# A change to a kernel

A Trainium2 kernel in raw Bass. Each change is traced through the code before it is run; then its result is given, and at the end why.

## The inputs

From the reference program:

~~~python
kernel_name = 'mk_adj_preln_d4_adj_r2_86c03c'
~~~

The reference program's inputs, by name, type and shape:

~~~text
x: float32 [4096, 64]
adj: float32 [4096, 4096]
L0_gnn_t: float32 [1]
L1_gnn_weight: float32 [64, 64]
L2_gnn_W: float32 [64, 64]
L2_gnn_b: float32 [64]
L3_gnn_W_gat: float32 [64, 64]
L3_gnn_a_gat: float32 [128, 1]
L3_gnn_w_ih_e: float32 [192, 128]
L3_gnn_w_hh_e: float32 [192, 64]
L3_gnn_b_ih_e: float32 [192]
L3_gnn_b_hh_e: float32 [192]
L3_gnn_w_ih_n: float32 [192, 64]
L3_gnn_w_hh_n: float32 [192, 64]
L3_gnn_b_ih_n: float32 [192]
L3_gnn_b_hh_n: float32 [192]
~~~

## The kernel

This version passes the check below. Parts that the changes do not touch are left out, as marked.

~~~python
from contextlib import ExitStack
import numpy as np
import concourse.bass as bass
from concourse import mybir
F32 = mybir.dt.float32
F32R = mybir.dt.float32r
BF16 = mybir.dt.bfloat16
ALU = mybir.AluOpType
ACT = mybir.ActivationFunctionType
AX_X = mybir.AxisListType.X
P = 128
EPS = 1e-5
F_CONST, B_CONST, R_CONST = 1.0, 0.1, 0.01
ALPHA = 0.2
NEG_INF = -9000000000000000.0
ABSENT = -3.0e38
def gnn_stack(nc, x, adj, bd1, w2s, b2, wgat_t2, a2, wih_n_t, b_in, we1, we2, haug, out):
    N, D = x.shape
    RT = N // P
    IT = 4
    BLK = IT * P
    NB = N // BLK
    NQ = 4
    QC = N // NQ
    NT = N // P
    NS = NT // 2
    SQ = NS // NQ
    G3 = 3 * D
    EV = G3 + 2
    GT = 4
    NG = NT // GT
    NSLOT = 4
    turned_dram = nc.dram_tensor("turned_adj", (NB, NG, P, GT * BLK), F32, kind="Internal").ap()
    turned_chunks = turned_dram.rearrange("b (q g) p n -> b q p g n", q=NQ)
    adj_blocks = adj.rearrange("(b t p) j -> b p t j", t=IT, p=P)
    x_rows = x.rearrange("(t p) d -> p t d", p=P)
    out_rows = out.rearrange("(b t p) d -> b p t d", t=IT, p=P)
    with ExitStack() as ctx:
        def sb(name, shape, dt=F32):
            return ctx.enter_context(nc.sbuf_tensor(name, shape, dt))
        def sem(name):
            return ctx.enter_context(nc.semaphore(name))
        PS = ctx.enter_context(nc.psum_tensor("PS", [P, 8, 512], F32))
        TURN, ACC_A, ACC_P, ACC_M, ACC_N, TAIL, TAIL2 = 0, 2, 3, 4, 5, 6, 7
        G4 = PS[:, 4:8, :]
        U4 = PS[:, 0:2, 0:2 * G3].rearrange("p b (h g) -> p b h g", h=2)
        G1, U1 = PS[:, 6:7, :], PS[:, 0, :]
        WIDE = 1
        nat = sb("nat", [P, NQ, IT, QC])
        chunk = nat[:].rearrange("p q t (k n) -> p q (t k) n", n=BLK)
        spill = sb("spill", [P, NSLOT * GT * BLK])
        groups = spill[:].rearrange("p (g k n) -> p g k n", g=NSLOT, k=GT)
        H3T = spill[0:D, 0:N]
# ... lines 54 to 57 left out
        X = sb("X", [P, RT, D])
        H_buf = sb("H_buf", [P, RT * 2 * D])
        H01 = H_buf[:].rearrange("p (t d) -> p t d", t=RT)
        H3 = H_buf[:, 0:RT * D].rearrange("p (t d) -> p t d", t=RT)
        RH, PN, NN, OO = (H_buf[:, RT * D + k * 2 * IT * D:RT * D + (k + 1) * 2 * IT * D]
                          .rearrange("p (k t d) -> p k t d", k=2, t=IT) for k in range(4))
        H2 = sb("H2", [P, RT, D])
        H3HL = sb("H3HL", [P, RT, 2 * D], F32R)
# ... lines 66 to 71 left out
        b2_sb = sb("b2_sb", [P, D])
# ... lines 73 to 83 left out
        LG = 8
        xc = sb("xc", [P, LG, D])
        sq = sb("sq", [P, LG, D])
        st = sb("st", [P, 5, LG])
        hrow = sb("hrow", [P, IT, D])
        wrow = sb("wrow", [P, IT, D])
# ... lines 90 to 100 left out
        V = sb("V", [P, IT, 3])
        E = sb("E", [P, IT, 3])
        sm = sb("sm", [P, 4, IT])
        row_term = sb("row_term", [P, 2, IT])
        pr = sb("pr", [P, IT, 2])
        T1 = sb("T1", [P, IT, G3])
        TH = sb("TH", [P, 2, IT, 2 * D])
# ... lines 108 to 110 left out
        nat_loaded = [sem(f"nat_loaded{i}") for i in range(NQ)]
# ... lines 112 to 115 left out
        turned = sem("turned")
        spilled = [sem(f"spilled{i}") for i in range(NSLOT)]
        step_used = sem("step_used")
        even_out = sem("even_out")
        odd_out = sem("odd_out")
        signs_done = sem("signs_done")
        above_done = sem("above_done")
# ... lines 123 to 127 left out
        var_ready = sem("var_ready")
        std_ready = sem("std_ready")
        h_ready = sem("h_ready")
        tail_ready = sem("tail_ready")
        rows_ready = sem("rows_ready")
        hT_made = sem("hT_made")
        hT_saved = sem("hT_saved")
# ... lines 135 to 150 left out
        block = ctx.enter_context(nc.Block())
        def over_blocks(eng, body, last_apart):
            body(0, True, False)
            with eng.Fori(1, NB - 1 if last_apart else NB) as b:
                body(b, False, False)
            if last_apart:
                body(NB - 1, False, True)
        def either_way(eng, pass3):
            eng.wait_ge(any_below_ready, 1)
            some = eng.value_load(any_below[0:1, 0:1], min_val=0, max_val=1)
            with eng.If(some != 0):
                pass3(True)
            with eng.Else():
                pass3(False)
        def sums_saved(b, below):
            return 2 * NB + b * (4 if below else 2)
        def group_free(eng, b, g):
            if not (isinstance(b, int) and b == 0 and g < NSLOT):
                eng.wait_ge(spilled[g % NSLOT], 16 * (b * (NG // NSLOT) + g // NSLOT))
        def all_spilled(eng):
            for k in range(NSLOT):
                eng.wait_ge(spilled[k], 16 * (NG // NSLOT) * NB)
        @block.sync
        def _(sp):
            for g in range(RT // LG):
                sp.dma_start(X[:, g * LG:(g + 1) * LG, :], x_rows[:, g * LG:(g + 1) * LG, :]).then_inc(x_loaded[g], 16)
            sp.dma_start(bd1_sb[:], bd1).then_inc(bd1_loaded, 16)
            def load_adj(b, q):
                sp.dma_start(nat[:, q, :, :], adj_blocks[b, :, :, q * QC:(q + 1) * QC]).then_inc(nat_loaded[q], 16)
            def spill_group(b, g):
                sp.wait_ge(even_out, b * NS + (g + 1) * GT // 2)
                sp.wait_ge(odd_out, b * NS + (g + 1) * GT // 2)
                sp.dma_start(turned_dram[b, g], spill[:, (g % NSLOT) * GT * BLK:(g % NSLOT + 1) * GT * BLK])\
                  .then_inc(spilled[g % NSLOT], 16)
            def load_turned(b, q):
                sp.dma_start(chunk[:, q, :, :].rearrange("p (g k) n -> p g (k n)", k=GT),
                             turned_chunks[b, q]).then_inc(nat_loaded[q], 16)
            for q in range(NQ):
                load_adj(0, q)
            with sp.Fori(1, NB) as b:
                for q in range(NQ):
                    spill_group(b - 1, 2 * q)
                    spill_group(b - 1, 2 * q + 1)
                    sp.wait_ge(turned, (b - 1) * NT + (q + 1) * 2 * SQ + 4)
                    load_adj(b, q)
            for g in range(NG):
                spill_group(NB - 1, g)
            for k in range(NSLOT):
                sp.wait_ge(spilled[k], 16 * (NG // NSLOT) * (NB - 1))
            sp.wait_ge(turned, NB * NT)
            sp.wait_ge(signs_done, NB * NQ * IT)
            sp.wait_ge(above_done, NB * NQ * IT)
            for q in range(NQ):
                load_turned(0, q)
            all_spilled(sp)
            for p in (1, 2):
                if p == 2:
                    for q in range(NQ):
                        sp.wait_ge(step_used, (NB - 1) * NS + (q + 1) * SQ)
                        load_turned(0, q)
                with sp.Fori(1, NB) as b:
                    for q in range(NQ):
                        sp.wait_ge(step_used, ((p - 1) * NB + b - 1) * NS + (q + 1) * SQ)
                        load_turned(b, q)
        @block.gpsimd
        def _(pool):
            nc.gpsimd.memset(ident[:], 0.0)
            pool.drain()
            nc.gpsimd.affine_select(out=ident[:], in_=ident[:], compare_op=ALU.not_equal, fill=1.0, base=0,
                                    pattern=[[-1, P]], channel_multiplier=1).then_inc(ident_made, 1)
            with nc.allow_non_contiguous_dma(reason="the diagonal"):
                loads = [(w2s_sb, w2s), (wg_sb, wgat_t2), (a2_sb, a2), (wn_sb, wih_n_t),
                         (we1_sb, we1), (we2_sb, we2), (haug_sb, haug),
                         (b2_sb, b2.to_broadcast([P, D])), (b_in_sb, b_in.to_broadcast([P, D]))]
                for dst, src in loads:
                    pool.dma_start(dst[:, 0:src.shape[1]], src).then_inc(w_loaded, 16)
                diag = bass.AP(tensor=adj.tensor, offset=adj.offset, ap=[[N + 1, P], [P * (N + 1), RT], [1, 1]])
                pool.dma_start(dN[:].rearrange("p (t o) -> p t o", o=1), diag).then_inc(w_loaded, 16)
            with pool.Fori(0, NB) as b:
                pool.wait_ge(out_ready, b * IT + IT)
                pool.dma_start(out_rows[b], X[:, bass.ds(b * IT, IT), :]).then_inc(stored, 16)
            pool.wait_ge(stored, 16 * NB)
        N_LOADS = 10
        @block.tensor
        def _(pe):
            def turn(b, s):
                if s % SQ == 0:
                    pe.wait_ge(nat_loaded[(s // SQ) % NQ], 16 * (b + s // NS + 1))
                for c in (2 * s, 2 * s + 1):
                    q, k = (c // (2 * SQ)) % NQ, c % (2 * SQ)
                    for it in range(IT):
                        ins = pe.transpose(PS[:, TURN + c % 2, it * P:(it + 1) * P],
                                           nat[:, q, it, k * P:(k + 1) * P], ident[:])
                    ins.then_inc(turned, 1)
            def products(p, b, s, below):
                cs = (2 * s, 2 * s + 1)
                for c in cs:
                    A = groups[:, (c // GT) % NSLOT, c % GT, :] if p == 0 else chunk[:, c // (2 * SQ), c % (2 * SQ), :]
                    if p == 0:
                        ins = pe.matmul(PS[:, ACC_A, :], H01[:, c, :], A, start=c == 0, stop=c == NT - 1)
                    else:
                        half = slice(D * (c % 2), D * (c % 2) + D)
                        ins = pe.matmul(PS[half, ACC_A, :], (H2, H3)[p - 1][:, c, :], A, start=c < 2, stop=c >= NT - 2)
                if p == 2:
                    if s == NS - 1:
                        ins.then_inc(sums_a, 1)
                    for c in cs if below else ():
                        half = slice(D * (c % 2), D * (c % 2) + D)
                        pe.matmul(PS[half, ACC_N, :], H3[:, c, :], low[:, c % 4, :], start=c < 2, stop=c >= NT - 2)
                    if s == 0 and not (isinstance(b, int) and b == 0):
                        pe.wait_ge(acc_saved, sums_saved(b, below))
                    for c in cs:
                        ins = pe.matmul(PS[:, ACC_P, :], H3HL[:, c, :], pos[:, c % 8, :], start=c == 0, stop=c == NT - 1)
                    for c in cs if below else ():
                        ins = pe.matmul(PS[:, ACC_M, :], H3HL[:, c, :], neg[:, c % 4, :], start=c == 0, stop=c == NT - 1)
                if p > 0:
                    ins.then_inc(step_used, 1)
                elif s == NS - 1:
                    ins.then_inc(acc_full, 1)
            def tail12(p, b):
                pe.wait_ge(acc_saved, p * NB + b + 1)
                for it in range(IT):
                    rows = saved[:, 0, it * P:(it + 1) * P]
                    w, n = ((bd1_sb, 2 * D), (w2s_sb, D))[p]
                    ins = pe.matmul(PS[:, TAIL, it * n:(it + 1) * n], rows, w[:], start=True, stop=True)
                ins.then_inc(tail_ready, 1)
            def turn_h3(b):
                for it in range(IT):
                    ins = pe.transpose(PS[0:D, TAIL2, it * P:(it + 1) * P], hrow[:, it, :], ident[:])
                ins.then_inc(hT_made, 1)
            def tail3(b, it, below):
                cols = slice(it * P, (it + 1) * P)
                if it == 0:
                    pe.wait_ge(acc_saved, sums_saved(b + 1, below))
                    pe.wait_ge(hT_block, b + 1)
                elif below:
                    pe.wait_ge(pn_ready, b * IT + it)
                G = G1[:, 0, :] if below else G4[:, it, :]
                U = U1[:, 0:G3] if below else U4[:, it // 2, it % 2, :]
                pe.matmul(G, hT[:, cols], haug_sb[:], start=True, stop=False, skip_group_check=True)
                pe.matmul(G[:, D:D + EV], saved[:, 1, cols], we1_sb[:], start=False, stop=not below, skip_group_check=True)
                if below:
                    pe.matmul(G[:, D:D + EV], saved[:, 2, cols], we2_sb[:], start=False, stop=True, skip_group_check=True)
                    pe.matmul(U1[:, G3:2 * G3], saved[:, 3, cols], v2_sb[:], start=True, stop=True)
                ins = pe.matmul(U, saved[:, 0, cols], v2_sb[:], start=True, stop=True)
                if below or it == IT - 1:
                    ins.then_inc(tail_ready, 1)
            def widen_diag(b):
                pe.wait_ge(diag_made, b + 1)
                pe.matmul(PS[0:D, WIDE, :], ones[:], diag_sq[:].rearrange("p t q -> p (t q)"),
                          start=True, stop=True).then_inc(diag_wide, 1)
            def pass_block(p, below=False):
                def body(b, first, last):
                    for s in range(NS):
                        if p == 0:
                            pe.wait_ge(even_out, b * NS + s + 1)
                            pe.wait_ge(odd_out, b * NS + s + 1)
                            if not (last and s == NS - 1):
                                turn(b, s + 1)
                        elif s % SQ == 0:
                            pe.wait_ge(nat_loaded[s // SQ], 16 * (p * NB + b + 1))
                        if p == 2 and s == 0:
                            widen_diag(b)
                        if s == 0 and not first:
                            pe.wait_ge(acc_saved, p * NB + b if p < 2 else sums_saved(b - 1, below) + (2 if below else 1))
                        if first and p == 0 and (2 * s) % LG == 0:
                            pe.wait_ge(h_ready, 2 * s // LG + 1)
                        if first and p > 0 and s == 0:
                            pe.wait_ge(rows_ready, p * NB)
                        if p == 2:
                            pe.wait_ge(masked, b * NS + s + 1)
                        if not first and p == 1 and s == 8:
                            pe.wait_ge(rows_ready, NB + b)
                        products(p, b, s, below)
                        if not first and p < 2 and s == 2:
                            tail12(p, b - 1)
                        if not first and p == 1 and s == 8:
                            turn_h3(b - 1)
                        if not first and p == 2 and s in ((1, 4, 7, 10) if below else (1, 2, 3, 4)):
                            tail3(b - 1, (s - 1) // (3 if below else 1), below)
                return body
            pe.wait_ge(ident_made, 1)
            pe.wait_ge(consts_made, 1)
# ... lines 334 to 336 left out
            pe.wait_ge(w_loaded, 16 * N_LOADS)
            pe.matmul(PS[:, TAIL2, 0:2], wg_sb[:], a2_sb[:], start=True, stop=True)
            pe.matmul(PS[:, TAIL2, 2:2 + G3], wg_sb[:], wn_sb[:], start=True, stop=True).then_inc(prod_made, 1)
            tail12(0, NB - 1)
            pe.wait_ge(below_counted, 1)
            pe.matmul(PS[0:1, TAIL2, 0:1], below_p[:], ones[:, 0:1], start=True, stop=True).then_inc(below_summed, 1)
            over_blocks(pe, pass_block(1), False)
            tail12(1, NB - 1)
            pe.wait_ge(rows_ready, 2 * NB)
            turn_h3(NB - 1)
            pe.wait_ge(hT_saved, NB)
            def pass3(below):
                over_blocks(pe, pass_block(2, below), False)
                for it in range(IT):
                    tail3(NB - 1, it, below)
            either_way(pe, pass3)
        @block.scalar
        def _(act):
            def out_even(b, s):
                g, k = divmod(2 * s, GT)
                act.wait_ge(turned, b * NT + 2 * s + 1)
                if k == 0:
                    group_free(act, b, g)
                nc.scalar.copy(groups[:, g % NSLOT, k, :], PS[:, TURN, :]).then_inc(even_out, 1)
            def count_signs(b, s, first):
                q, it = s // SQ, s % SQ
                act.drain()
                if s == 0 and not first:
                    act.wait_ge(counts_taken, b)
                nc.scalar.activation(junk_a[:], nat[:, q, it, :], ACT.Sign,
                                     accum_out=sgn_blk[:, it, q:q + 1]).then_inc(signs_done, 1)
            def save(p, b):
                act.wait_ge(*((acc_full, b + 1) if p == 0 else (step_used, (b + 1) * NS)))
                nc.scalar.copy(saved[:, 0, :], PS[:, ACC_A, :]).then_inc(acc_saved, 1)
            def deviations(n_before, tiles):
                act.wait_ge(var_ready, n_before + 1)
                nc.scalar.activation(st[:, 3, 0:tiles], st[:, 2, 0:tiles], ACT.Sqrt, bias=eps_sb[:],
                                     scale=1.0 / D).then_inc(std_ready, 1)
            def save_h3t(b):
                act.wait_ge(hT_made, b + 1)
                nc.scalar.copy(H3T[:, bass.ds(b * BLK, BLK)], PS[0:D, TAIL2, :]).then_inc(hT_saved, 1)
            def fetch_hT(b):
                nc.scalar.copy(hT[0:D, :], H3T[:, bass.ds(b * BLK, BLK)]).then_inc(hT_block, 1)
            def a1(u, G, n):
                act.wait_ge(v_ready, u + 1)
                nc.scalar.activation(E[:, 0:n, :], V[:, 0:n, :], ACT.Exp)
                nc.scalar.activation(TH[:, 0, 0:n, :], G[:, :, D:3 * D], ACT.Tanh, scale=0.5).then_inc(e_ready, 1)
            def a2_(u, U, n):
                act.wait_ge(p_ready, u + 1)
                for k in range(n):
                    src = U[:, 0:G3] if n == 1 else U[:, k // 2, k % 2, :]
                    ins = nc.scalar.activation(T1[:, k, :], src, ACT.Copy, scale=pr[:, k, 0:1])
                ins.then_inc(t_ready, 1)
            def a3(u, n):
                act.wait_ge(g_ready, u + 1)
                nc.scalar.activation(TH[:, 1, 0:n, :], T1[:, 0:n, 0:2 * D], ACT.Tanh, scale=0.5).then_inc(r_ready, 1)
            def a4(u, n):
                act.wait_ge(pn_ready, u + 1)
                nc.scalar.activation(NN[:, :, 0:n, :], PN[:, :, 0:n, :], ACT.Tanh).then_inc(n_ready, 1)
# ... lines 396 to 412 left out
            def pass_block(p, below=False):
                def body(b, first, last):
                    for s in range(NS):
                        if p == 0:
                            out_even(b, s)
                        if not first and s == 0 and p < 2:
                            save(p, b - 1)
                        if p == 0 and first and s // SQ + 1 < RT // LG and s % 2 == 0:
                            deviations(2 * (s // SQ + 1) + s % SQ // 2, LG)
                        if p == 0:
                            count_signs(b, s, first)
                        if not first and p < 2 and s == 5:
                            deviations(2 * (RT // LG) + p * NB + b - 1, IT)
                        if not first and p == 1 and s == 10:
                            save_h3t(b - 1)
                        if p == 2:
                            if not first:
                                tail3_step(b - 1, s, below)
                            if s == (NS - 2 if below else 9):
                                fetch_hT(b)
                return body
            act.wait_ge(consts_made, 1)
            for n in range(2):
                deviations(n, LG)
            over_blocks(act, pass_block(0), True)
            save(0, NB - 1)
            deviations(2 * (RT // LG) + NB - 1, IT)
            all_spilled(act)
            over_blocks(act, pass_block(1), False)
            save(1, NB - 1)
# ... lines 443 to 445 left out
            def pass3(below):
                over_blocks(act, pass_block(2, below), False)
                for s in range(NS):
                    tail3_step(NB - 1, s, below)
            either_way(act, pass3)
        @block.vector
        def _(dve):
            def wide(col, n):
                return col.rearrange("p (t o) -> p t o", o=1).to_broadcast([P, n, D])
            def norm_a(src, tiles):
                dve.tensor_reduce(st[:, 0, 0:tiles], src, AX_X, ALU.add)
                dve.drain()
                dve.tensor_scalar(st[:, 1, 0:tiles], st[:, 0, 0:tiles], 1.0 / D, None, ALU.mult)
                dve.drain()
                dve.tensor_tensor(xc[:, 0:tiles, :], src, wide(st[:, 1, 0:tiles], tiles), ALU.subtract)
                dve.drain()
                dve.tensor_tensor(sq[:, 0:tiles, :], xc[:, 0:tiles, :], xc[:, 0:tiles, :], ALU.mult)
                dve.drain()
                dve.tensor_reduce(st[:, 2, 0:tiles], sq[:, 0:tiles, :], AX_X, ALU.add).then_inc(var_ready, 1)
            def norm_b(dst, tiles, n_before):
                dve.wait_ge(std_ready, n_before + 1)
                dve.reciprocal(st[:, 4, 0:tiles], st[:, 3, 0:tiles])
                dve.drain()
                return dve.scalar_tensor_tensor(dst, xc[:, 0:tiles, :], 0.0, wide(st[:, 4, 0:tiles], tiles),
                                                ALU.max, ALU.mult)
            def out_odd(b, s):
                g, k = divmod(2 * s + 1, GT)
                dve.wait_ge(turned, b * NT + 2 * s + 2)
                if k == 1:
                    group_free(dve, b, g)
                dve.tensor_copy(groups[:, g % NSLOT, k, :], PS[:, TURN + 1, :]).then_inc(odd_out, 1)
            def count_above(b, s):
                q, it = s // SQ, s % SQ
                dve.drain()
                dve.tensor_scalar(junk_v[:], nat[:, q, it, :], 0.0, None, ALU.is_gt, ALU.add,
                                  accum_out=pos_blk[:, it, q:q + 1]).then_inc(above_done, 1)
            def take_counts(b):
                dve.drain()
                dve.wait_ge(signs_done, (b + 1) * NQ * IT)
                dve.tensor_reduce(sgn_n[:, bass.ds(b * IT, IT)], sgn_blk[:], AX_X, ALU.add)
                dve.tensor_reduce(pos_n[:, bass.ds(b * IT, IT)], pos_blk[:], AX_X, ALU.add).then_inc(counts_taken, 1)
            def tail1_a(b):
                t = bass.ds(b * IT, IT)
                dve.wait_ge(tail_ready, b + 1)
                Q = PS[:, TAIL, :].rearrange("p (t n) -> p t n", t=IT)
                dve.tensor_tensor(wrow[:], Q[:, :, 0:D], H01[:, t, 0:D], ALU.mult)
                dve.tensor_tensor(X[:, t, :], X[:, t, :], Q[:, :, D:2 * D], ALU.add)
                dve.drain()
                dve.tensor_reduce(row_term[:, 0, :], wrow[:], AX_X, ALU.add)
                dve.drain()
                dve.tensor_scalar(row_term[:, 1, :], row_term[:, 0, :], -R_CONST, F_CONST, ALU.mult, ALU.add)
                dve.drain()
                dve.tensor_tensor(X[:, t, :], X[:, t, :], wide(row_term[:, 1, :], IT), ALU.add)
                dve.drain()
                norm_a(X[:, t, :], IT)
            def tail1_b(b):
                norm_b(H2[:, bass.ds(b * IT, IT), :], IT, 2 * (RT // LG) + b).then_inc(rows_ready, 1)
            def tail2_a(b):
                t = bass.ds(b * IT, IT)
                dve.wait_ge(tail_ready, NB + b + 1)
                Q = PS[:, TAIL, 0:IT * D].rearrange("p (t n) -> p t n", t=IT)
                dve.tensor_tensor(X[:, t, :], X[:, t, :], b2_sb[:].rearrange("p (o d) -> p o d", o=1).to_broadcast([P, IT, D]), ALU.add)
                dve.drain()
                dve.tensor_tensor(X[:, t, :], X[:, t, :], Q, ALU.add)
                dve.drain()
                norm_a(X[:, t, :], IT)
            def tail2_b(b):
                t = bass.ds(b * IT, IT)
                norm_b(hrow[:], IT, 2 * (RT // LG) + NB + b)
                dve.drain()
                dve.tensor_copy(H3[:, t, :], hrow[:])
                dve.tensor_copy(H3HL[:, t, 0:D], hrow[:])
                dve.drain()
                dve.tensor_tensor(H3HL[:, t, D:2 * D], hrow[:], H3HL[:, t, 0:D].bitcast(F32), ALU.subtract).then_inc(rows_ready, 1)
            def mask(b, s, below):
                b, s = b + s // NS, s % NS
                if s % SQ == 0:
                    dve.wait_ge(nat_loaded[s // SQ], 16 * (2 * NB + b + 1))
                dve.wait_ge(step_used, NB * NS + b * NS + s + 1 - (2 if below else 4))
                cs = (2 * s, 2 * s + 1)
                for c in cs:
                    A = chunk[:, c // (2 * SQ), c % (2 * SQ), :]
                    ins = dve.tensor_scalar(pos[:, c % 8, :], A, 0.0, None, ALU.is_gt)
                for c in cs if below else ():
                    A = chunk[:, c // (2 * SQ), c % (2 * SQ), :]
                    dve.tensor_scalar(neg[:, c % 4, :], A, 0.0, None, ALU.is_lt)
                    dve.tensor_scalar(low[:, c % 4, :], A, 0.0, None, ALU.min)
                if below:
                    dve.drain()
                for c in cs if below else ():
                    A = chunk[:, c // (2 * SQ), c % (2 * SQ), :]
                    ins = dve.tensor_scalar(A, A, 0.0, None, ALU.max)
                ins.then_inc(masked, 1)
            def make_diag(b):
                dve.tensor_tensor(diag_sq[:], ident[:].rearrange("p (o q) -> p o q", o=1).to_broadcast([P, IT, P]),
                                  dN[:, bass.ds(b * IT, IT)].rearrange("p (t o) -> p t o", o=1).to_broadcast([P, IT, P]),
                                  ALU.mult).then_inc(diag_made, 1)
            def own_terms(b, below):
                dve.drain()
                dve.wait_ge(diag_wide, b + 1)
                W = PS[0:D, WIDE, :]
                for k, op in ((0, ALU.max), (1, ALU.is_gt), (2, ALU.is_lt), (3, ALU.min))[:4 if below else 2]:
                    dve.scalar_tensor_tensor(own[0:D, k, :], W, 0.0, H3T[:, bass.ds(b * BLK, BLK)], op, ALU.mult)
            def save3(b, below):
                dve.drain()
                dve.wait_ge(sums_a, b + 1)
                for n, (k, bank) in enumerate(((0, ACC_A), (3, ACC_N), (1, ACC_P), (2, ACC_M)) if below
                                              else ((0, ACC_A), (1, ACC_P))):
                    if n == 1:
                        dve.wait_ge(step_used, (NB + b + 1) * NS)
                    dve.tensor_tensor(saved[:, k, :], PS[:, bank, :], own[:, k, :], ALU.subtract).then_inc(acc_saved, 1)
            def last_dim(ap, n, w):
                return ap.rearrange("p (t o) -> p t o", o=1).to_broadcast([P, n, w])
            def d1(u, t, G, n):
                dve.wait_ge(tail_ready, 2 * NB + u + 1)
                ev = G[:, :, 4 * D:4 * D + 2]
                dve.tensor_scalar(V[:, 0:n, 0:2], ev, ALPHA, None, ALU.mult)
# ... lines 563 to 569 left out
                dve.drain()
                dve.tensor_tensor(V[:, 0:n, :], V[:, 0:n, :], last_dim(sm[:, 0, 0:n], n, 3), ALU.subtract).then_inc(v_ready, 1)
            def d2(u, t, n):
                dve.wait_ge(e_ready, u + 1)
                dve.tensor_tensor(V[:, 0:n, :], E[:, 0:n, :], cnt[:, t, :], ALU.mult)
                dve.drain()
                dve.tensor_reduce(sm[:, 1, 0:n], V[:, 0:n, :], AX_X, ALU.add)
                dve.drain()
                dve.reciprocal(sm[:, 2, 0:n], sm[:, 1, 0:n])
                dve.drain()
                dve.tensor_tensor(pr[:, 0:n, :], E[:, 0:n, 0:2], last_dim(sm[:, 2, 0:n], n, 2), ALU.mult).then_inc(p_ready, 1)
            def d3(u, G, n, below):
                dve.wait_ge(t_ready, u + 1)
                if below:
                    dve.scalar_tensor_tensor(T1[:, 0, :], U1[:, G3:2 * G3], pr[:, 0, 1:2], T1[:, 0, :], ALU.mult, ALU.add)
                    dve.drain()
                dve.tensor_tensor(T1[:, 0:n, 0:2 * D], T1[:, 0:n, 0:2 * D], G[:, :, 6 * D:8 * D], ALU.add).then_inc(g_ready, 1)
                dve.tensor_tensor(T1[:, 0:n, 2 * D:G3], T1[:, 0:n, 2 * D:G3],
                                  b_in_sb[:].rearrange("p (o d) -> p o d", o=1).to_broadcast([P, n, D]), ALU.add)
            def d4(u, G, n):
                dve.wait_ge(r_ready, u + 1)
                for k, hn in ((0, G[:, :, 0:D]), (1, G[:, :, 5 * D:6 * D])):
                    dve.scalar_tensor_tensor(RH[:, k, 0:n, :], TH[:, k, 0:n, 0:D], 1.0, hn, ALU.add, ALU.mult)
                dve.drain()
                dve.scalar_tensor_tensor(PN[:, 1, 0:n, :], RH[:, 1, 0:n, :], 0.5, T1[:, 0:n, 2 * D:G3], ALU.mult, ALU.add)
                dve.scalar_tensor_tensor(PN[:, 0, 0:n, :], RH[:, 0, 0:n, :], 0.5, G[:, :, 3 * D:4 * D], ALU.mult, ALU.add)\
                    .then_inc(pn_ready, 1)
            def d5(u, t, n):
                dve.wait_ge(n_ready, u + 1)
                for k in range(2):
                    dve.tensor_tensor(OO[:, k, 0:n, :], H3[:, t, :], NN[:, k, 0:n, :], ALU.subtract)
                dve.drain()
                for k in range(2):
                    dve.scalar_tensor_tensor(OO[:, k, 0:n, :], TH[:, k, 0:n, D:2 * D], 1.0, OO[:, k, 0:n, :], ALU.add, ALU.mult)
            def d6(t, n):
                dve.drain()
                dve.tensor_tensor(OO[:, 0, 0:n, :], OO[:, 0, 0:n, :], OO[:, 1, 0:n, :], ALU.add)
                dve.tensor_tensor(NN[:, 0, 0:n, :], NN[:, 0, 0:n, :], NN[:, 1, 0:n, :], ALU.add)
                dve.drain()
                dve.scalar_tensor_tensor(RH[:, 0, 0:n, :], OO[:, 0, 0:n, :], 0.5, NN[:, 0, 0:n, :], ALU.mult, ALU.add)
                dve.drain()
                dve.tensor_tensor(RH[:, 1, 0:n, :], RH[:, 0, 0:n, :], last_dim(dN[:, t], n, D), ALU.mult)
                dve.drain()
                dve.tensor_tensor(X[:, t, :], X[:, t, :], RH[:, 1, 0:n, :], ALU.add).then_inc(out_ready, n)
            def tail3_step(b, s, below):
                if below:
# ... lines 616 to 628 left out
                if k == 2:
                    d4(u, G, n)
                if k == (2 if below else 3):
                    d5(u, t, n)
                if k == (2 if below else 4):
                    d6(t, n)
            def pass_block(p, below=False):
                def body(b, first, last):
                    for s in range(NS):
                        if p == 0:
                            out_odd(b, s)
                        if p == 0 and first and (g := s // SQ + 1) < RT // LG:
                            if s % SQ == 0:
                                first_norm(g)
                            if s % SQ == 2:
                                second_norm(g)
                        if p == 0:
                            count_above(b, s)
                            if s == NS - 1:
                                take_counts(b)
                        if p < 2 and not first and s == 3:
                            (tail1_a, tail2_a)[p](b - 1)
                        if p < 2 and not first and s == 6:
                            (tail1_b, tail2_b)[p](b - 1)
                        if p == 2:
                            if s == 0 and not first:
                                save3(b - 1, below)
                            ahead = 0 if below else 2
                            if first and s == 0:
                                for k in range(ahead):
                                    mask(b, k, below)
                            if s == 1:
                                own_terms(b, below)
                            if not (last and s + ahead >= NS):
                                mask(b, s + ahead, below)
                            if not first:
                                tail3_step(b - 1, s, below)
                            if s == 5 and not last:
                                make_diag(b + 1)
                return body
            def first_norm(g):
                t = slice(g * LG, (g + 1) * LG)
                dve.wait_ge(x_loaded[g], 16)
                norm_a(X[:, t, :], LG)
                norm_b(H01[:, t, 0:D], LG, 2 * g)
                dve.drain()
                dve.scalar_tensor_tensor(X[:, t, :], H01[:, t, 0:D], -B_CONST, X[:, t, :], ALU.mult, ALU.add)
            def second_norm(g):
                t = slice(g * LG, (g + 1) * LG)
                dve.drain()
                norm_a(X[:, t, :], LG)
                norm_b(H01[:, t, D:2 * D], LG, 2 * g + 1).then_inc(h_ready, 1)
            def take_products():
                dve.wait_ge(w_loaded, 16 * N_LOADS)
                dve.wait_ge(prod_made, 1)
                for w, k in ((we1_sb, 0), (we2_sb, 1)):
                    dve.tensor_copy(w[:, G3:G3 + 1], PS[:, TAIL2, k:k + 1])
                    dve.tensor_copy(w[:, G3 + 1:EV], PS[:, TAIL2, 1 - k:2 - k])
                dve.tensor_copy(v2_sb[:], PS[:, TAIL2, 2:2 + G3])
            def count_rows():
                dve.drain()
                dve.tensor_scalar(dsign[:, 0, :], dN[:], 0.0, None, ALU.is_gt)
                dve.tensor_scalar(dsign[:, 1, :], dN[:], 0.0, None, ALU.is_lt)
                dve.tensor_tensor(sgn_n[:], pos_n[:], sgn_n[:], ALU.subtract)
                dve.drain()
                dve.tensor_reduce(below_p[:], sgn_n[:], AX_X, ALU.add).then_inc(below_counted, 1)
                dve.tensor_tensor(cnt[:, :, 0], pos_n[:], dsign[:, 0, :], ALU.subtract)
                dve.tensor_tensor(cnt[:, :, 1], sgn_n[:], dsign[:, 1, :], ALU.subtract)
                dve.drain()
                dve.tensor_tensor(sgn_n[:], cnt[:, :, 0], cnt[:, :, 1], ALU.add)
                dve.tensor_scalar(pen[:], cnt[:, :, 0:2], 0.0, ABSENT, ALU.is_equal, ALU.mult)
                dve.drain()
                dve.tensor_scalar(cnt[:, :, 2], sgn_n[:], -1.0, float(N), ALU.mult, ALU.add)
                dve.wait_ge(below_summed, 1)
                dve.tensor_scalar(any_below[:], PS[0:1, TAIL2, 0:1], 0.0, None, ALU.not_equal).then_inc(any_below_ready, 1)
            dve.memset(eps_sb[:], EPS)
            dve.memset(ones[:], 1.0)
            dve.memset(hT[:], 1.0)
            dve.memset(V[:], NEG_INF).then_inc(consts_made, 1)
            first_norm(0)
            second_norm(0)
            over_blocks(dve, pass_block(0), True)
            tail1_a(NB - 1)
            tail1_b(NB - 1)
            take_products()
            count_rows()
            over_blocks(dve, pass_block(1), False)
            tail2_a(NB - 1)
            tail2_b(NB - 1)
            all_spilled(dve)
            dve.memset(own, 0.0)
            make_diag(0)
            dve.wait_ge(hT_saved, NB)
            def pass3(below):
                over_blocks(dve, pass_block(2, below), True)
                save3(NB - 1, below)
                for s in range(NS):
                    tail3_step(NB - 1, s, below)
            either_way(dve, pass3)
def kernel(**inputs):
    import concourse.bacc as bacc
    from concourse.bass_utils import run_bass_kernel_spmd
    a = {k: np.asarray(v) for k, v in inputs.items()}
    D = a["x"].shape[1]
# ... lines 733 to 759 left out
    for name, v in arrays.items():
        v = np.ascontiguousarray(v)
        maps[f"in_{name}"] = v
        args.append(nc.dram_tensor(f"in_{name}", v.shape, mybir.dt.from_np(v.dtype), kind="ExternalInput").ap())
    out = nc.dram_tensor("out", a["x"].shape, F32, kind="ExternalOutput").ap()
# ... lines 765 to 768 left out
~~~

## The check

Each version is built for the chip and then run in the instruction-level simulator with its race detector on. The run must end, and the outputs must be finite and agree with the reference within bounds. A version can fail by a data race, a semaphore race, a deadlock, NaN or inf, wrong values, a read of memory that it has not written, or a refusal by the build. The simulator fills memory that was never written with NaN and refuses most reads of bytes that still belong to an earlier tile.

## Change 1, to the kernel above

~~~diff
--- before.py
+++ after.py
@@ -32,6 +32,8 @@
     NSLOT = 4
     turned_dram = nc.dram_tensor("turned_adj", (NB, NG, P, GT * BLK), F32, kind="Internal").ap()
     turned_chunks = turned_dram.rearrange("b (q g) p n -> b q p g n", q=NQ)
+    turned_back = bass.AP(tensor=turned_dram.tensor, offset=turned_chunks[NB - 1].offset,
+                          ap=[[-NT * P * BLK, NB]] + [list(d) for d in turned_chunks[0].ap])
     adj_blocks = adj.rearrange("(b t p) j -> b p t j", t=IT, p=P)
     x_rows = x.rearrange("(t p) d -> p t d", p=P)
     out_rows = out.rearrange("(b t p) d -> b p t d", t=IT, p=P)
@@ -170,6 +172,12 @@
         def all_spilled(eng):
             for k in range(NSLOT):
                 eng.wait_ge(spilled[k], 16 * (NG // NSLOT) * NB)
+        def block_of(p, i):
+            return i if p != 1 else NB - 1 - i
+        def step_of(p, s):
+            return s if p != 1 else (s + NS // 2) % NS
+        def loads_done(p, i, q):
+            return 16 * (p * NB + i + 1 - (0 if p == 0 else p - 1 + (q >= NQ // 2)))
         @block.sync
         def _(sp):
             for g in range(RT // LG):
@@ -182,9 +190,9 @@
                 sp.wait_ge(odd_out, b * NS + (g + 1) * GT // 2)
                 sp.dma_start(turned_dram[b, g], spill[:, (g % NSLOT) * GT * BLK:(g % NSLOT + 1) * GT * BLK])\
                   .then_inc(spilled[g % NSLOT], 16)
-            def load_turned(b, q):
+            def load_turned(chunks, b, q):
                 sp.dma_start(chunk[:, q, :, :].rearrange("p (g k) n -> p g (k n)", k=GT),
-                             turned_chunks[b, q]).then_inc(nat_loaded[q], 16)
+                             chunks[b, q]).then_inc(nat_loaded[q], 16)
             for q in range(NQ):
                 load_adj(0, q)
             with sp.Fori(1, NB) as b:
@@ -195,23 +203,27 @@
                     load_adj(b, q)
             for g in range(NG):
                 spill_group(NB - 1, g)
-            for k in range(NSLOT):
-                sp.wait_ge(spilled[k], 16 * (NG // NSLOT) * (NB - 1))
-            sp.wait_ge(turned, NB * NT)
-            sp.wait_ge(signs_done, NB * NQ * IT)
-            sp.wait_ge(above_done, NB * NQ * IT)
             for q in range(NQ):
-                load_turned(0, q)
+                if q < NQ // 2:
+                    for g in (2 * q, 2 * q + 1):
+                        sp.wait_ge(spilled[g], 16 * ((NG // NSLOT) * NB - 1))
+                sp.wait_ge(turned, min((NB - 1) * NT + (q + 1) * 2 * SQ + 4, NB * NT))
+                if q == NQ - 1:
+                    sp.wait_ge(signs_done, NB * NQ * IT)
+                    sp.wait_ge(above_done, NB * NQ * IT)
+                load_turned(turned_back, 0 if q < NQ // 2 else 1, q)
+            for q in range(NQ // 2):
+                sp.wait_ge(step_used, NS // 2 + (q + 1) * SQ)
+                load_turned(turned_back, 1, q)
+            with sp.Fori(2, NB) as i:
+                for k in range(NQ):
+                    sp.wait_ge(step_used, (i - 1) * NS + (k + 1) * SQ)
+                    load_turned(turned_back, i, (k + NQ // 2) % NQ)
             all_spilled(sp)
-            for p in (1, 2):
-                if p == 2:
-                    for q in range(NQ):
-                        sp.wait_ge(step_used, (NB - 1) * NS + (q + 1) * SQ)
-                        load_turned(0, q)
-                with sp.Fori(1, NB) as b:
-                    for q in range(NQ):
-                        sp.wait_ge(step_used, ((p - 1) * NB + b - 1) * NS + (q + 1) * SQ)
-                        load_turned(b, q)
+            with sp.Fori(1, NB) as b:
+                for q in range(NQ):
+                    sp.wait_ge(step_used, (NB + b - 1) * NS + (q + 1) * SQ)
+                    load_turned(turned_chunks, b, q)
         @block.gpsimd
         def _(pool):
             nc.gpsimd.memset(ident[:], 0.0)
@@ -231,6 +243,7 @@
                 pool.dma_start(out_rows[b], X[:, bass.ds(b * IT, IT), :]).then_inc(stored, 16)
             pool.wait_ge(stored, 16 * NB)
         N_LOADS = 10
+        TAIL_STEPS = (3, 4, 5, 6, 7, 9)
         @block.tensor
         def _(pe):
             def turn(b, s):
@@ -242,15 +255,16 @@
                         ins = pe.transpose(PS[:, TURN + c % 2, it * P:(it + 1) * P],
                                            nat[:, q, it, k * P:(k + 1) * P], ident[:])
                     ins.then_inc(turned, 1)
-            def products(p, b, s, below):
-                cs = (2 * s, 2 * s + 1)
+            def products(p, b, s, below, first):
+                kept = p == 1 and first and s < NS // 2
+                cs = (2 * step_of(p, s), 2 * step_of(p, s) + 1)
                 for c in cs:
-                    A = groups[:, (c // GT) % NSLOT, c % GT, :] if p == 0 else chunk[:, c // (2 * SQ), c % (2 * SQ), :]
+                    A = groups[:, (c // GT) % NSLOT, c % GT, :] if p == 0 or kept else chunk[:, c // (2 * SQ), c % (2 * SQ), :]
                     if p == 0:
                         ins = pe.matmul(PS[:, ACC_A, :], H01[:, c, :], A, start=c == 0, stop=c == NT - 1)
                     else:
                         half = slice(D * (c % 2), D * (c % 2) + D)
-                        ins = pe.matmul(PS[half, ACC_A, :], (H2, H3)[p - 1][:, c, :], A, start=c < 2, stop=c >= NT - 2)
+                        ins = pe.matmul(PS[half, ACC_A, :], (H2, H3)[p - 1][:, c, :], A, start=s == 0, stop=s == NS - 1)
                 if p == 2:
                     if s == NS - 1:
                         ins.then_inc(sums_a, 1)
@@ -307,8 +321,9 @@
                             pe.wait_ge(odd_out, b * NS + s + 1)
                             if not (last and s == NS - 1):
                                 turn(b, s + 1)
-                        elif s % SQ == 0:
-                            pe.wait_ge(nat_loaded[s // SQ], 16 * (p * NB + b + 1))
+                        elif s % SQ == 0 and not (p == 1 and first and s < NS // 2):
+                            q = step_of(p, s) // SQ
+                            pe.wait_ge(nat_loaded[q], loads_done(p, b, q))
                         if p == 2 and s == 0:
                             widen_diag(b)
                         if s == 0 and not first:
@@ -319,12 +334,12 @@
                             pe.wait_ge(rows_ready, p * NB)
                         if p == 2:
                             pe.wait_ge(masked, b * NS + s + 1)
-                        if not first and p == 1 and s == 8:
+                        if not first and p == 1 and s == 12:
                             pe.wait_ge(rows_ready, NB + b)
-                        products(p, b, s, below)
+                        products(p, b, s, below, first)
                         if not first and p < 2 and s == 2:
                             tail12(p, b - 1)
-                        if not first and p == 1 and s == 8:
+                        if not first and p == 1 and s == 12:
                             turn_h3(b - 1)
                         if not first and p == 2 and s in ((1, 4, 7, 10) if below else (1, 2, 3, 4)):
                             tail3(b - 1, (s - 1) // (3 if below else 1), below)
@@ -374,7 +389,7 @@
                                      scale=1.0 / D).then_inc(std_ready, 1)
             def save_h3t(b):
                 act.wait_ge(hT_made, b + 1)
-                nc.scalar.copy(H3T[:, bass.ds(b * BLK, BLK)], PS[0:D, TAIL2, :]).then_inc(hT_saved, 1)
+                nc.scalar.copy(H3T[:, bass.ds(block_of(1, b) * BLK, BLK)], PS[0:D, TAIL2, :]).then_inc(hT_saved, 1)
             def fetch_hT(b):
                 nc.scalar.copy(hT[0:D, :], H3T[:, bass.ds(b * BLK, BLK)]).then_inc(hT_block, 1)
             def a1(u, G, n):
@@ -421,9 +436,9 @@
                             deviations(2 * (s // SQ + 1) + s % SQ // 2, LG)
                         if p == 0:
                             count_signs(b, s, first)
-                        if not first and p < 2 and s == 5:
+                        if not first and p < 2 and s == TAIL_STEPS[-1]:
                             deviations(2 * (RT // LG) + p * NB + b - 1, IT)
-                        if not first and p == 1 and s == 10:
+                        if not first and p == 1 and s == 13:
                             save_h3t(b - 1)
                         if p == 2:
                             if not first:
@@ -484,43 +499,57 @@
                 dve.wait_ge(signs_done, (b + 1) * NQ * IT)
                 dve.tensor_reduce(sgn_n[:, bass.ds(b * IT, IT)], sgn_blk[:], AX_X, ALU.add)
                 dve.tensor_reduce(pos_n[:, bass.ds(b * IT, IT)], pos_blk[:], AX_X, ALU.add).then_inc(counts_taken, 1)
-            def tail1_a(b):
+            def norm_step(src, tiles, k):
+                dve.drain()
+                if k == 0:
+                    dve.tensor_reduce(st[:, 0, 0:tiles], src, AX_X, ALU.add)
+                    dve.drain()
+                    dve.tensor_scalar(st[:, 1, 0:tiles], st[:, 0, 0:tiles], 1.0 / D, None, ALU.mult)
+                if k == 1:
+                    dve.tensor_tensor(xc[:, 0:tiles, :], src, wide(st[:, 1, 0:tiles], tiles), ALU.subtract)
+                    dve.drain()
+                    dve.tensor_tensor(sq[:, 0:tiles, :], xc[:, 0:tiles, :], xc[:, 0:tiles, :], ALU.mult)
+                if k == 2:
+                    dve.tensor_reduce(st[:, 2, 0:tiles], sq[:, 0:tiles, :], AX_X, ALU.add).then_inc(var_ready, 1)
+            def tail1_step(b, k):
                 t = bass.ds(b * IT, IT)
-                dve.wait_ge(tail_ready, b + 1)
-                Q = PS[:, TAIL, :].rearrange("p (t n) -> p t n", t=IT)
-                dve.tensor_tensor(wrow[:], Q[:, :, 0:D], H01[:, t, 0:D], ALU.mult)
-                dve.tensor_tensor(X[:, t, :], X[:, t, :], Q[:, :, D:2 * D], ALU.add)
-                dve.drain()
-                dve.tensor_reduce(row_term[:, 0, :], wrow[:], AX_X, ALU.add)
-                dve.drain()
-                dve.tensor_scalar(row_term[:, 1, :], row_term[:, 0, :], -R_CONST, F_CONST, ALU.mult, ALU.add)
-                dve.drain()
-                dve.tensor_tensor(X[:, t, :], X[:, t, :], wide(row_term[:, 1, :], IT), ALU.add)
-                dve.drain()
-                norm_a(X[:, t, :], IT)
-            def tail1_b(b):
-                norm_b(H2[:, bass.ds(b * IT, IT), :], IT, 2 * (RT // LG) + b).then_inc(rows_ready, 1)
-            def tail2_a(b):
-                t = bass.ds(b * IT, IT)
-                dve.wait_ge(tail_ready, NB + b + 1)
-                Q = PS[:, TAIL, 0:IT * D].rearrange("p (t n) -> p t n", t=IT)
-                dve.tensor_tensor(X[:, t, :], X[:, t, :], b2_sb[:].rearrange("p (o d) -> p o d", o=1).to_broadcast([P, IT, D]), ALU.add)
-                dve.drain()
-                dve.tensor_tensor(X[:, t, :], X[:, t, :], Q, ALU.add)
-                dve.drain()
-                norm_a(X[:, t, :], IT)
-            def tail2_b(b):
-                t = bass.ds(b * IT, IT)
-                norm_b(hrow[:], IT, 2 * (RT // LG) + NB + b)
-                dve.drain()
-                dve.tensor_copy(H3[:, t, :], hrow[:])
-                dve.tensor_copy(H3HL[:, t, 0:D], hrow[:])
-                dve.drain()
-                dve.tensor_tensor(H3HL[:, t, D:2 * D], hrow[:], H3HL[:, t, 0:D].bitcast(F32), ALU.subtract).then_inc(rows_ready, 1)
+                if k == 0:
+                    dve.wait_ge(tail_ready, b + 1)
+                    Q = PS[:, TAIL, :].rearrange("p (t n) -> p t n", t=IT)
+                    dve.tensor_tensor(wrow[:], Q[:, :, 0:D], H01[:, t, 0:D], ALU.mult)
+                    dve.tensor_tensor(X[:, t, :], X[:, t, :], Q[:, :, D:2 * D], ALU.add)
+                if k == 1:
+                    dve.drain()
+                    dve.tensor_reduce(row_term[:, 0, :], wrow[:], AX_X, ALU.add)
+                    dve.drain()
+                    dve.tensor_scalar(row_term[:, 1, :], row_term[:, 0, :], -R_CONST, F_CONST, ALU.mult, ALU.add)
+                    dve.drain()
+                    dve.tensor_tensor(X[:, t, :], X[:, t, :], wide(row_term[:, 1, :], IT), ALU.add)
+                if k in (2, 3, 4):
+                    norm_step(X[:, t, :], IT, k - 2)
+                if k == 5:
+                    norm_b(H2[:, t, :], IT, 2 * (RT // LG) + b).then_inc(rows_ready, 1)
+            def tail2_step(i, k):
+                t = bass.ds(block_of(1, i) * IT, IT)
+                if k == 0:
+                    dve.wait_ge(tail_ready, NB + i + 1)
+                    Q = PS[:, TAIL, 0:IT * D].rearrange("p (t n) -> p t n", t=IT)
+                    dve.tensor_tensor(X[:, t, :], X[:, t, :], b2_sb[:].rearrange("p (o d) -> p o d", o=1).to_broadcast([P, IT, D]), ALU.add)
+                    dve.drain()
+                    dve.tensor_tensor(X[:, t, :], X[:, t, :], Q, ALU.add)
+                if k in (2, 3, 4):
+                    norm_step(X[:, t, :], IT, k - 2)
+                if k == 5:
+                    norm_b(hrow[:], IT, 2 * (RT // LG) + NB + i)
+                    dve.drain()
+                    dve.tensor_copy(H3[:, t, :], hrow[:])
+                    dve.tensor_copy(H3HL[:, t, 0:D], hrow[:])
+                    dve.drain()
+                    dve.tensor_tensor(H3HL[:, t, D:2 * D], hrow[:], H3HL[:, t, 0:D].bitcast(F32), ALU.subtract).then_inc(rows_ready, 1)
             def mask(b, s, below):
                 b, s = b + s // NS, s % NS
                 if s % SQ == 0:
-                    dve.wait_ge(nat_loaded[s // SQ], 16 * (2 * NB + b + 1))
+                    dve.wait_ge(nat_loaded[s // SQ], loads_done(2, b, s // SQ))
                 dve.wait_ge(step_used, NB * NS + b * NS + s + 1 - (2 if below else 4))
                 cs = (2 * s, 2 * s + 1)
                 for c in cs:
@@ -642,14 +671,12 @@
                                 first_norm(g)
                             if s % SQ == 2:
                                 second_norm(g)
+                        if p < 2 and not first and s in TAIL_STEPS:
+                            (tail1_step, tail2_step)[p](b - 1, TAIL_STEPS.index(s))
                         if p == 0:
                             count_above(b, s)
                             if s == NS - 1:
                                 take_counts(b)
-                        if p < 2 and not first and s == 3:
-                            (tail1_a, tail2_a)[p](b - 1)
-                        if p < 2 and not first and s == 6:
-                            (tail1_b, tail2_b)[p](b - 1)
                         if p == 2:
                             if s == 0 and not first:
                                 save3(b - 1, below)
@@ -708,13 +735,13 @@
             first_norm(0)
             second_norm(0)
             over_blocks(dve, pass_block(0), True)
-            tail1_a(NB - 1)
-            tail1_b(NB - 1)
+            for k in range(len(TAIL_STEPS)):
+                tail1_step(NB - 1, k)
             take_products()
             count_rows()
             over_blocks(dve, pass_block(1), False)
-            tail2_a(NB - 1)
-            tail2_b(NB - 1)
+            for k in range(len(TAIL_STEPS)):
+                tail2_step(NB - 1, k)
             all_spilled(dve)
             dve.memset(own, 0.0)
             make_diag(0)
~~~

### Trace

1. The diff in order:
   - `turned_back`: DRAM view with a negative block step.
   - `block_of`, `step_of`, `loads_done`: index and count helpers.
   - `load_turned` takes a view. The sync tail, pass-1 and pass-2 loads are rewritten, touching `spilled`, `turned`, `signs_done`, `above_done`, `step_used` and `nat_loaded`.
   - `TAIL_STEPS` is new.
   - `products`: pass 1 uses rotated chunks, takes half of the first block from `groups`, and has start/stop by `s`.
   - PE: `nat_loaded` waits change, and `turn_h3` moves to s 12.
   - ACT: `save_h3t` writes a reversed column block at s 13, and `deviations` moves to s 9.
   - DVE: both tails are split into six steps, and `mask` has a new wait count.

2. Sizes. `spill_group` takes groups 2q and 2q+1 for four q, so NG=8, NT=32, N=4096, NB=8, NS=16, SQ=4. A TAIL bank of 512 as IT*2*D gives D=64.

3. Addressing of `turned_back`. One block holds NG*P*GT*BLK = NT*P*BLK elements, equal to the step's magnitude. Index 0 is block 7, index 1 is block 6, index 7 is block 0. With `i` from 2 to 7 the offset runs from block 5 to block 0, never below zero. The remaining dims come from `turned_chunks[0].ap`, so `chunks[b, q]` keeps shape p, g, n. The source is DRAM, so the Trainium skill's SBUF restriction on partitions (page "DMA: Bandwidth & Descriptors") does not bear on it. A builder objection to a negative outer step under a register index cannot be excluded from the printed lines, but the indexed result has only positive steps.

4. Do the kept chunks really sit in `spill`? In pass 1 with s 0..7, `step_of` gives 8..15, so c is 16..31, groups 4..7, slots 0..3. The last pass-0 writers of those slots are block 7 groups 4..7. PE waited for `even_out` and `odd_out` at 128 in pass 0, so all bytes are visible to it. Dtype and shape match the pass-0 operand.

5. Who overwrites `spill` while PE reads it? `save_h3t` writes `spill[0:D, 0:N]`, first at block index 1, s 13, after `hT_made` 1. PE raises that in `turn_h3(0)` at index 1, s 12, behind every kept matmul; the skill page "TensorE: Matmul & The Clock Gate" states that matmuls complete in program order. The spill DMAs' reads are closed by `all_spilled(act)`. `own` is defined in lines left out and may alias `spill`. Its memset follows `tail2_step(7, 0)`, which waits for `tail_ready` 16, and `all_spilled(dve)`, so both kinds of reader are done.

6. First loads of pass 1, source side. Block 7 group g<4 is the 15th spill on slot g, count 240. The wait is `16 * (2*8 - 1)` = 240. Could the 16th DMA fill that count early? Groups 4..7 are copied into the slot only after `group_free` waits for 16*(7*2+1) = 240, and sync issues the 16th only after those copies' counts. The 15th has landed in full before the 16th exists. For q 2 and 3 the source is block 6 groups 4..7, the 14th spill per slot, count 224. The q 0 and 1 iterations already waited for 240 on all four slots.

7. First loads, destination side. Readers of `nat[:, q]` are PE turns, `count_signs` and `count_above` at steps 4q..4q+3. `turned` thresholds are 236, 244, 252 and min(260,256)=256. Value 252 covers c up to 27, and turns of q 2 end at c=23. Sync has also passed `spill_group(7, 7)`, waiting for both out counts at 128. Step 15's copies follow the count instructions up to step 14 on each FIFO engine, with drains between. Only q 3 includes step 15, and it waits for `signs_done` and `above_done` in full. Nothing is overwritten early.

8. Load counts. After pass 0 each q holds 8 loads, 128.
   - q 0,1 at i=0: `loads_done(1,0,q)` = 16*9 = 144, the ninth load.
   - q 2,3 at i=1: 16*(8+1+1-1) = 144, also their ninth, as i=0 was skipped.
   - Pass 1, i=7: q 0,1 give 256, q 2,3 give 240.
   - Pass 2, block 0: 16*(17-1)=256 and 16*(17-2)=240. These equal the same final loads, holding block 0, which pass 2 needs.
   - Pass 2, block 7: 368 and 352, each seven more loads.
   
   All agree with the loads issued.

9. Buffer reuse in pass 1. Index 0, s 8..11 reads q 0. The index-1 load waits for `8 + 4` = 12, and q 1 waits for 16. For i=2, k=0 the wait is 20: steps 0..3 of index 1 used q 2, and the load goes to (0+2)%4 = 2. With k=2 the wait is 28, after s 8..11 on q 0. At i=7, k=3 the wait is 112 and the load is q 1. Pass 2 at b=1, q 0 waits for 8*16+4 = 132, the first four steps of pass 2. Each reader is counted before its bytes are replaced, and no two loads on one `nat_loaded[q]` are in flight together.

10. Does `mask` with `below` alter block 0 in `nat` while pass 1 still reads it? Its `step_used` wait is 127 at s=0, one short of 128, a suspicious value. DVE reaches `mask` only after `tail2_step(7, 0)` saw `tail_ready` 16, behind every pass-1 product. The wait before it already closes this.

11. Accumulation. `start=s == 0` touches each 64-partition half once, as `c < 2` did. The halves lie in different quadrants, so the page "PSUM — Partial Sum Buffer" keeps their bits apart. In pass 1 the first step has c 16 and 17, so the old condition would have been wrong and the new one fits. `H2[:, c, :]` follows the same rotated c.

12. Reversed rows. Sequence index i yields rows of block 7-i. `tail2_step` uses `block_of(1, i)` for X, H3 and H3HL, and `save_h3t` uses it for H3T. Semaphore counts stay on i. Pass 3 reads by true b after `rows_ready` 16 and `hT_saved` 8.

13. Split tails. k=0 at s 3 waits for PE's tail at s 2; k=4 at s 7 raises `var_ready`; ACT computes at s 9; k=5 at s 9 waits for `std_ready`. Can ACT be stuck? At s 9 it needs only `turned` for step 9, which follows DVE's copy at s 8. No cycle. `norm_step` opens with a drain, as does tail1 k=1; `xc` and `st` are shared with the first norms only in block 0, which has no tail. tail2 k=1 does nothing, and k=2 drains before reading X. The tail1 k=5 write to H2 follows the drain inside `norm_b`.

14. `turn_h3` at s 12 waits for `rows_ready` 8+b, raised by DVE at s 9 with no need of later PE steps. That wait also orders DVE's TAIL read before the next `tail12`. ACT's s 13 read of TAIL2 precedes its next `save`, which PE awaits before the next transpose. `hrow` is rewritten only after the following `tail_ready`, behind the transpose.

15. Weighing. No missing order, wrong count or cycle was found. The riskiest new access is the kept read of `spill`, closed against H3T by `act.wait_ge(hT_made, b + 1)`. The remaining doubt is the builder's handling of the negative-step view and `NB - 1 - i` on a register, plus the hidden aliases. A pass is expected.

Verdict before the run: it passes the check (chance of passing: 85 in 100).

### Result

The version passed the check.

## Why change 1 passed

A near version produced NaN or inf:

~~~text
NonfiniteError: turned_adj has 524288 nan elements, 100%
~~~

From that version to this one (the hunks that bear on the fault; 2 others are left out):

~~~diff
--- before.py
+++ after.py
@@ -168,7 +170,7 @@
             if not (isinstance(b, int) and b == 0 and g < NSLOT):
                 eng.wait_ge(spilled[g % NSLOT], 16 * (b * (NG // NSLOT) + g // NSLOT))
-        def all_spilled(eng, slots=range(NSLOT)):
-            for k in slots:
-                eng.wait_ge(spilled[k], 16 * ((NG // NSLOT) * NB - 1))
+        def all_spilled(eng):
+            for k in range(NSLOT):
+                eng.wait_ge(spilled[k], 16 * (NG // NSLOT) * NB)
         def block_of(p, i):
             return i if p != 1 else NB - 1 - i
@@ -200,25 +202,27 @@
                     sp.wait_ge(turned, (b - 1) * NT + (q + 1) * 2 * SQ + 4)
                     load_adj(b, q)
-            for g in range(NG - NSLOT):
+            for g in range(NG):
                 spill_group(NB - 1, g)
             for q in range(NQ):
                 if q < NQ // 2:
-                    all_spilled(sp, (2 * q, 2 * q + 1))
+                    for g in (2 * q, 2 * q + 1):
+                        sp.wait_ge(spilled[g], 16 * ((NG // NSLOT) * NB - 1))
                 sp.wait_ge(turned, min((NB - 1) * NT + (q + 1) * 2 * SQ + 4, NB * NT))
                 if q == NQ - 1:
                     sp.wait_ge(signs_done, NB * NQ * IT)
                     sp.wait_ge(above_done, NB * NQ * IT)
-                load_turned(NB - 1 if q < NQ // 2 else NB - 2, q)
+                load_turned(turned_back, 0 if q < NQ // 2 else 1, q)
             for q in range(NQ // 2):
                 sp.wait_ge(step_used, NS // 2 + (q + 1) * SQ)
-                load_turned(NB - 2, q)
+                load_turned(turned_back, 1, q)
             with sp.Fori(2, NB) as i:
                 for k in range(NQ):
                     sp.wait_ge(step_used, (i - 1) * NS + (k + 1) * SQ)
-                    load_turned(block_of(1, i), (k + NQ // 2) % NQ)
+                    load_turned(turned_back, i, (k + NQ // 2) % NQ)
+            all_spilled(sp)
             with sp.Fori(1, NB) as b:
                 for q in range(NQ):
                     sp.wait_ge(step_used, (NB + b - 1) * NS + (q + 1) * SQ)
-                    load_turned(b, q)
+                    load_turned(turned_chunks, b, q)
         @block.gpsimd
         def _(pool):
~~~

The easiest break is block 7, groups 4 to 7, in `turned_dram`. Pass 1 does not need them from DRAM: for its first block the `kept` test makes PE read them from `groups`, and only q 0 and 1 are loaded. The next pass does need them: `load_turned(turned_chunks, b, q)` at b=7, q 2 and 3, reads exactly those groups.

Here `for g in range(NG)` writes all eight groups. `all_spilled(sp)` then waits for 16 * 2 * 8 = 256 on each slot before that pass's DRAM loads. The rule that the full increment means the data has landed is the Trainium skill's, on its DMA page.

The near version had `for g in range(NG - NSLOT)`, so groups 4 to 7 of block 7 were never written. Its `all_spilled` asked for only 240, so nothing hung. One load reads two groups: 2 * 128 * 4 * 512 = 524288 elements, the size in the message, all NaN. The checker's NaN fill of unwritten memory gives that. The message does not name the load; likely it is b=7, q=2, the first to meet the gap. The lines printed do not show why `turned_back` replaced `block_of(1, i)` in the loads.

The trace in hindsight. The forecast was right. Steps 5, 6 and 8 carried most of it: the kept `spill` reads, the 240 and 224 source counts, and the load counts. The real risk was only partly closed. No step asked whether block 7's groups 4 to 7 reach DRAM for the last pass; step 6 checked groups 0 to 3 and block 6, and step 8 counted loads, not their source.

Step 13 is false in "At s 9 it needs only `turned` for step 9": ACT also waits there in `act.wait_ge(var_ready, n_before + 1)`, which DVE raises at s 7, so no cycle follows. Step 7 is loose in "with drains between": no drain stands between the count instruction of step 14 and the copy of step 15, but q 0 to 2 need only the counts up to step 11, which later drains do close, and q 3 waits for the counts themselves.

The result settles the builder doubts in steps 3 and 15 about the negative step and `NB - 1 - i`. The alias of `own` in step 5 was a guess on left-out lines.

To carry over. When a pass starts to reuse on-chip copies instead of reloading them, check that a later pass that still reads the same DRAM regions has them written, and that its wait counts those last stores.
